# A change to a kernel

A Trainium2 kernel in raw Bass. Each change is traced through the code before it is run; then its result is given, and at the end why.

## The inputs

From the reference program:

~~~python
kernel_name = 'mk_prb_d1_jaxref_r8_9037d1'
_drawn_inputs = setup_inputs
def setup_inputs(seed: int=0):
    np.random.seed(seed)
    _w = jnp.asarray
    def _L0_attn_setup():
        import jax, jax.numpy as jnp
        import numpy as np
        EMBED_DIM = 128
        NUM_HEADS = 16
        HEAD_DIM = EMBED_DIM // NUM_HEADS
        BATCH = 2
        SEQ = 256
        NEG_INF = float('-inf')
        key = jax.random.key(seed)
        k1, k2, k3, k4, k5 = jax.random.split(key, 5)
        return {'query': jax.random.normal(k1, (BATCH, SEQ, EMBED_DIM), dtype=jnp.float32), 'key': jax.random.normal(k2, (BATCH, SEQ, EMBED_DIM), dtype=jnp.float32), 'value': jax.random.normal(k3, (BATCH, SEQ, EMBED_DIM), dtype=jnp.float32), 'in_proj_weight': jax.random.normal(k4, (3 * EMBED_DIM, EMBED_DIM), dtype=jnp.float32) * (1.0 / np.sqrt(EMBED_DIM)), 'out_proj_weight': jax.random.normal(k5, (EMBED_DIM, EMBED_DIM), dtype=jnp.float32) * (1.0 / np.sqrt(EMBED_DIM))}
    _L0_attn_in = _L0_attn_setup()
    def _L0_ffn_setup():
        import jax, jax.numpy as jnp
        import numpy as np
        H, I, E_ROUTED, TOP_K = (128, 352, 7, 2)
        B, S = (4, 256)
        def _expert(h, g, u, d):
            return jnp.einsum('...i,hi->...h', jax.nn.silu(h @ g.T) * (h @ u.T), d)
        key = jax.random.key(seed)
        ks = jax.random.split(key, 10)
        sc = 0.02
        return {'x': jax.random.normal(ks[0], (B, S, H), dtype=jnp.float32), 'sg': jax.random.normal(ks[1], (I, H), dtype=jnp.float32) * sc, 'su': jax.random.normal(ks[2], (I, H), dtype=jnp.float32) * sc, 'sd': jax.random.normal(ks[3], (H, I), dtype=jnp.float32) * sc, 'rg': jax.random.normal(ks[4], (E_ROUTED, I, H), dtype=jnp.float32) * sc, 'ru': jax.random.normal(ks[5], (E_ROUTED, I, H), dtype=jnp.float32) * sc, 'rd': jax.random.normal(ks[6], (E_ROUTED, H, I), dtype=jnp.float32) * sc, 'wr': jax.random.normal(ks[7], (E_ROUTED, H), dtype=jnp.float32) * sc, 'rb': jnp.zeros((E_ROUTED,), dtype=jnp.float32)}
    _L0_ffn_in = _L0_ffn_setup()
    _d = {'L0_attn_query': _L0_attn_in['query'], 'L0_attn_key': _L0_attn_in['key'], 'L0_attn_value': _L0_attn_in['value'], 'L0_attn_in_proj_weight': _L0_attn_in['in_proj_weight'], 'L0_attn_out_proj_weight': _L0_attn_in['out_proj_weight'], 'L0_ffn_sg': _L0_ffn_in['sg'], 'L0_ffn_su': _L0_ffn_in['su'], 'L0_ffn_sd': _L0_ffn_in['sd'], 'L0_ffn_rg': _L0_ffn_in['rg'], 'L0_ffn_ru': _L0_ffn_in['ru'], 'L0_ffn_rd': _L0_ffn_in['rd'], 'L0_ffn_wr': _L0_ffn_in['wr'], 'L0_ffn_rb': _L0_ffn_in['rb']}
    _x0 = _d['L0_attn_query']
    _d['L0_attn_query'] = jax.random.normal(jax.random.fold_in(jax.random.key(seed), 1), (16, 256, 128), dtype=_x0.dtype)
    del _x0
    return _d
def setup_inputs(seed=0):
    import zlib
    import numpy as np
    out = dict(_drawn_inputs(seed))
    spreads = {'L0_ffn_rb': (0.0, 0.8)}
    factors = {'L0_ffn_sg': 5.812,
     'L0_ffn_su': 5.644,
     'L0_ffn_sd': 5.678,
     'L0_ffn_rg': 8.0,
     'L0_ffn_ru': 8.0,
     'L0_ffn_rd': 8.0,
     'L0_ffn_wr': 8.0}
    for name, (base, spread) in spreads.items():
        noise = np.random.default_rng([zlib.crc32(name.encode()), seed]).standard_normal(out[name].shape)
        drawn = base * np.exp(spread * noise) if base else spread * noise
        out[name] = jnp.asarray(drawn.astype(out[name].dtype))
    for name, factor in factors.items():
        out[name] = (out[name] * factor).astype(out[name].dtype)
    return out
~~~

## The kernel

This version passes the check below. Parts that the changes do not touch are left out, as marked.

~~~python
from contextlib import ExitStack
import numpy as np
import concourse.bass as bass
from concourse import mybir
F32 = mybir.dt.float32
F32R = mybir.dt.float32r
BF16 = mybir.dt.bfloat16
I32 = mybir.dt.int32
U32 = mybir.dt.uint32
ALU = mybir.AluOpType
ACT = mybir.ActivationFunctionType
AX = mybir.AxisListType
NB, SEQ, EMB = 16, 256, 128
# ... lines 14 to 16 left out
TILES = NB * SEQ // 128
EXPERTS, INNER = 8, 352
ROUTED, TOPK = EXPERTS - 1, 2
TS = 512
# ... lines 21 to 24 left out
NR = NF + NH
NSH = NB * SEQ // TS
NT = NR + NSH
SUB = TS // 128
MT = 3
LIST = UNITS * HS
WHOLE = [r for r in range(NR) if r % 3 != 2 and r != NR - 1]
HALVES = [r for r in range(NR) if r not in WHOLE]
assert len(WHOLE) == NF and len(HALVES) == NH > ROUTED
def subs(r):
    return SUB if r in WHOLE else SUB // 2
def start(r):
    return TS * WHOLE.index(r) if r in WHOLE else TS * NF + HS * HALVES.index(r)
def scattered(r, ring):
    return sum(16 * subs(k) for k in range(r % ring, r + 1, ring))
EARLY = 2
def routed(i):
    return i - EARLY if EARLY <= i < EARLY + NR else None
def shared(i):
    return None if routed(i) is not None else i if i < EARLY else i - NR
def place(c):
    return c if c < EARLY else c + NR
def columns(i):
# ... lines 48 to 58 stand in the diff
    i, m = divmod(u, MT)
    if m == 2 and i - 1 in (EARLY + NR - 1, NT - 1):
        return i - 1
    if m == (1 - turning(i) if i < NT else 0) and i >= 2 and i - 2 not in (EARLY + NR - 1, NT - 1):
        return i - 2
    return None
def attention_parts(c):
    if c < 2:
        return None, 0
    if c < 4:
        return c - 2, MT * (place(c - 2) + 1)
    if c < 6:
        return None, MT * place(c - 4) + 1
    return c - 4, MT * (place(c - 4) + 1)
PARTS = {EARLY + r: EARLY + k for k, r in enumerate((12, 13, 15, 16))}
PARTS.update({place(4): 6, place(5): 7})
RESULT, ADDED, _n = {}, {}, 0
for _u in range(NT * MT + 3):
    if finished(_u) is not None and shared(finished(_u)) is not None:
        _n += 1
        RESULT[shared(finished(_u))] = _n
# ... lines 80 to 82 left out
def updated(c):
    return max(ADDED[c, k] for k in range(TOPK))
def before(c, n):
    return max([0] + [m for m in (RESULT[c], *(ADDED[c, k] for k in range(TOPK))) if m < n])
WB = 3 * 128
# ... lines 88 to 91 left out
GROUP = 4
NG = TILES // GROUP
NK = 6
ROW = EMB + 2
NXG, NYS, NYG = 7, 4, 4
# ... lines 97 to 101 left out
C_ID, C_MASK, C_LT, C_ONE, C_THR, C_IDX, C_TRI = 0, 128, 256, 384, 388, 404, 404 + 2 * NR
# ... lines 103 to 105 left out
S_IN, S_V, S_R, S_OUT, S_ALL = 0, 256, 384, 392, 520
HEAD = 384
PAIRS = ((0, 1), (2, 3))
def constants():
# ... lines 110 to 122 left out
    c[:, C_ROW:C_ROW + TILES] = t // SUB * TS + SUB * p[:, None] + t % SUB
# ... lines 124 to 133 left out
def build(nc, x_d, small_d, rb_d, w_d, const_d, out_d):
    with ExitStack() as ctx:
# ... lines 136 to 139 left out
        x_sb = sb("x_sb", [128, TILES, 128])
# ... lines 141 to 152 left out
        ident = const[:, C_ID:C_ID + 128]
        wd = nc.dram_tensor("wd", (EXPERTS * 128, 2 * WC), F32).ap()
        xs_d = nc.dram_tensor("xs", (LIST, ROW), F32).ap()
        ys_d = nc.dram_tensor("ys", (TOPK * NB * SEQ, EMB), F32).ap()
        qk_d = nc.dram_tensor("qk", (4 * HEADS * 32, 512), F32).ap()
        work = sb("work", [128, 5120])
        ring = sb("ring", [128, 5120], F32R)
        P = [work[:, 1536 * k:1536 * k + 1536] for k in range(2)]
# ... lines 161 to 186 left out
        ones = o_all[:, 1024:1024 + SUB * ROW]
# ... lines 188 to 199 left out
        xg = [xn_flat[:, SUB * ROW * k:SUB * ROW * (k + 1)].rearrange("p (j e) -> p j e", j=SUB) for k in range(NXG)]
        v_flat = v_all[:, :, :].rearrange("p t e -> p (t e)")
        yst = [v_flat[:, 512 * k:512 * k + 512] for k in range(NYS)]
        s_b = [v_flat[:, 2048 + 512 * k:2560 + 512 * k] for k in range(2)]
        hf = [v_flat[:, 3072 + 512 * k:3584 + 512 * k] for k in range(2)]
        ysb = [work[:, 4096 + 512 * k:4608 + 512 * k] for k in range(2)]
        yg = [[work[:, 1024 * a + 512 * k:1024 * a + 512 * k + 512].rearrange("p (j e) -> p j e", j=SUB)
               for k in range(TOPK)] for a in range(NYG)]
        fr = [ring[:, 512 * k:512 * k + 512] for k in range(10)]
        hh, hl = [qk_h[0], qk_l[0]], fr[4:6]
        xth, xtl = fr[1:3], [fr[3], fr[6]]
        def attention(c):
            k = attention_parts(c)[0]
            if k is None:
                return (fr[7], fr[9]) if c % 2 == 0 else (fr[8], fr[0])
            return xh_all[:, k * TS:(k + 1) * TS], xl_all[:, k * TS:(k + 1) * TS]
        ids = xn_all[:, :, EMB].bitcast(U32)
        gains = xn_all[:, :, EMB + 1]
        ps = ctx.enter_context(nc.psum_tensor("ps", [128, 8, 512], F32))
        S = [ps[:, h, 0:HEAD] for h in range(4)]
        T = [ps[:, 4 + h % 2, 0:HEAD] for h in range(4)]
        J, X = ps[:, 6, :], ps[:, 7, :]
        negm = ps[:, PAIRS[1][1], HEAD:HEAD + 8].rearrange("p (h t) -> p h t", t=2)
        TX = [ps[:, 4 + k, 0:256] for k in range(3)]
        VB = [ps[:, 4 + k, 0:272] for k in range(3)]
        G, U, Y = [ps[:, k, :] for k in (0, 1)], [ps[:, k, :] for k in (2, 3)], [ps[:, k, :] for k in (4, 5)]
        XT, YT = ps[:, 6, :], ps[:, 7, :]
        def ub(u):
            return Y[1] if u == 2 else U[u % 2]
# ... lines 229 to 235 left out
        names = ("pq pk hq hk lq lk S max0 max1 mhi mx Mt q4b ST ex sel PV OT T xc rc nm busy "
                 "xn xp xT xh xl V va lg tT oT wcp wlo wzg wsp rs var0 var rt rx selb id0 id1 cnts cnt pos tabs "
                 "split stz pad kzero kone mexp0 ones1 onesb vz v1 "
                 "G U s mul hh hl dn Yc YT yo xgT xth xtl oh ol ob out")
# ... lines 240 to 252 left out
        out_v = out_d.rearrange("b (s p) e -> p (b s) e", p=128)
# ... lines 254 to 281 left out
        def _(sp):
            for k in range(NG):
                part = slice(GROUP * k, GROUP * k + GROUP)
                sp.dma_start(x_sb[:, part, :], x_v[:, part, :]).then_inc(s_in[k], 16)
                if k == 0:
                    sp.dma_start(const[:, :], const_d).then_inc(s_cst, 16)
                    sp.dma_start(small[:, :], small_d).then_inc(s_sml, 16)
            sp.dma_start(rb[:, :], rb_d.partition_broadcast(128)).then_inc(s_rb, 16)
            def load_expert(e):
                if e >= 2:
                    sp.wait_ge(s["wsp"], e - 1)
                else:
                    sp.wait_ge(s["stz"], e + 1)
                whole, parts, _ = expert_loads(e)
                sp.dma_start(blocks[e % 2][:, 0:2, :, :], w_v[:, whole:whole + 2, :, :]).then_inc(s_wld[e % 2], 16)
                for t, a, z in parts:
                    sp.dma_start(blocks[e % 2][:, 2, 0:2, a:z], w_v[:, t, 0:2, a:z]).then_inc(s_wld[e % 2], 16)
                    sp.dma_start(blocks[e % 2][a:z, 2, 2, :], w_v[a:z, t, 2, :]).then_inc(s_wld[e % 2], 16)
            def store_expert(e):
                sp.wait_ge(s["wsp"], e + 1)
                sp.dma_start(wd[128 * e:128 * e + 128, :], wb[e % 3][:, :].bitcast(F32)).then_inc(s_wd[e % 3], 16)
            def heads_rows(b, r, a, z):
                rows = qk_d[b % 4 * 512:b % 4 * 512 + 512, a:z]
                return rows.rearrange("(g x) c -> g x c", x=32)[:, HD * r:HD * r + HD, :]
            sp.wait_ge(s["kzero"], 1)
            sp.wait_ge(s["kone"], 1)
            for b in range(4):
                sp.dma_start(heads_rows(b, 3, 0, 512), qk_f[:, :]).then_inc(s_one, 16)
            for n in STEPS:
                b, j = quad(n)
                if j == 2 and isb(b + 3):
                    sp.wait_ge(s["lq"], b + 4)
                    sp.wait_ge(s["lk"], b + 4)
                    if isb(b - 1):
                        sp.wait_ge(s["ST"], 8 * b)
                    hi, lo = qk_h[(b + 3) % 2], qk_l[(b + 3) % 2]
                    for r, q, k in ((0, hi, hi), (1, lo, hi), (2, hi, lo)):
                        for a, z, src in ((0, 512, q),) if q is k else ((0, 256, q), (256, 512, k)):
                            sp.dma_start(heads_rows(b + 3, r, a, z),
                                         src[:, a:z].bitcast(F32)).then_inc(s_qd[(b + 3) % 2], 16)
                if isq(n + NK):
                    m = n + NK
                    sp.wait_ge(s_qd[m // 4 % 2], stored(m // 4))
                    if isq(n):
                        sp.wait_ge(s["ST"], 2 * n + 2)
                    else:
                        sp.wait_ge(s_one, 64)
                    row = m // 4 % 4 * 512 + m % 4 * 128
                    sp.dma_start(qk4[m % NK].bitcast(F32), qk_d[row:row + 128, :]).then_inc(s_qk[m % NK], 16)
# ... lines 331 to 334 left out
                if n == -1:
                    sp.wait_ge(s["ones1"], 1)
                for k in range(emptied(n - 1), emptied(n)):
                    rows = xs_d[TS * k:TS * (k + 1), :].rearrange("(p j) e -> p (j e)", j=SUB)
                    sp.dma_start(rows, ones).then_inc(s_zero, 16)
            def load_weights(w):
                if w > NR + 1:
                    return
                if 1 <= w <= NR:
                    e = sp.value_load(etab[0:1, w - 1:w], min_val=0, max_val=ROUTED - 1)
                    rows = bass.ds(e * 128, 128)
                else:
                    rows = slice(ROUTED * 128, EXPERTS * 128)
                for m in range(MT):
                    if w >= 3:
                        sp.wait_ge(s["dn"], MT * (w - 4 + EARLY) + m + 1)
                    cols = slice(2 * WB * m, 2 * WB * (m + 1))
                    sp.dma_start(wb[w % 3][:, cols].bitcast(F32), wd[rows, cols]).then_inc(s_wb[w % 3][m], 16)
            def load_tokens(i):
                if i >= NR:
                    return
                if i >= NXG:
                    k = i - NXG
                    sp.wait_ge(s_ys[k % NYS], scattered(k, NYS))
                rows = xs_d[start(i):start(i) + 128 * subs(i), :].rearrange("(p j) e -> p j e", j=subs(i))
                sp.dma_start(xg[i % NXG][:, 0:subs(i), :], rows).then_inc(s_xg[i % NXG], 16)
            def load_results(c):
                if c >= NSH:
                    return
                if c >= NYG:
                    sp.wait_ge(s["ob"], updated(c - NYG))
                for k in range(TOPK):
                    row = k * NB * SEQ + TS * c
                    sp.dma_start(yg[c % NYG][k], ys_d[row:row + TS, :].rearrange("(p j) e -> p j e", j=SUB))\
                        .then_inc(s_yg[c % NYG], 16)
            sp.wait_ge(s["tabs"], 1)
            for k in range(3):
                sp.wait_ge(s_wd[k], 16 * len(range(k, EXPERTS, 3)))
            for w in range(3):
                load_weights(w)
            for sent_part in s_disp:
                sp.wait_ge(sent_part, TILES // 2 * 16)
            sp.wait_ge(s["lg"], NB)
            for r in range(3):
                load_tokens(r)
            for r in range(NR):
                load_tokens(r + 3)
                load_weights(r + 3)
            for r in range(NR - NYS, NR):
                sp.wait_ge(s_ys[r % NYS], scattered(r, NYS))
            for c in range(NYG):
# ... lines 386 to 394 stand in the diff
            pool.wait_ge(s_cst, 16)
            pool.tensor_copy(qk_f[:, 256:512], const[:, C_ONE:C_ONE + 1].to_broadcast([128, 256])).then_inc(s["kone"], 1)
            for buf in mexp:
                pool.memset(buf[:, :, :].bitcast(F32), 0.0).then_inc(s["mexp0"], 1)
            pool.memset(ones, 1.0).then_inc(s["ones1"], 1)
            for f in range(5, NB, 2):
                pool.wait_ge(s["rs"], f // 2 + 1)
                for t in (2 * f, 2 * f + 1):
                    last = pool.tensor_scalar(xn_all[:, t, 0:EMB], x_sb[:, t, :], mv[:, t, 0:1], rstd[:, t:t + 1],
                                              ALU.subtract, ALU.mult)
                last.then_inc(s["xp"], 1)
            for k, buf in enumerate(v_sb):
                pool.memset(buf, 0.0).then_inc(s["vz"], 1)
                pool.wait_ge(s["vz"], k + 1)
                pool.memset(buf[:, :, :, HD:HD + 1], 1.0).then_inc(s["v1"], 1)
            pool.memset(ones_b[:, :], 1.0).then_inc(s["onesb"], 1)
            def split_block(e, k):
                part, high, low = WB * k, 2 * WB * k, 2 * WB * k + WB
                if k == 0:
# ... lines 414 to 416 left out
                pool.tensor_copy(wb[e % 3][:, high:high + WB], stage[e % 2][:, part:part + WB]).then_inc(s["wcp"], 1)
                pool.wait_ge(s["wcp"], MT * e + k + 1)
                for c in range(0, WB, 128):
                    a, h, z = part + c, high + c, low + c
                    last = pool.tensor_tensor(wb[e % 3][:, z:z + 128], stage[e % 2][:, a:a + 128],
                                              wb[e % 3][:, h:h + 128].bitcast(F32), ALU.subtract)
                last.then_inc(s["wlo"], 1)
# ... lines 424 to 435 left out
            def sends(first, last):
                for m in range(first, last):
# ... lines 438 to 444 left out
            for n in STEPS:
                b, j = quad(n)
                between = max(sent(n - 1), sent(n) - 1)
                if isq(n):
                    for k, pair in enumerate(PAIRS[::-1]):
# ... lines 450 to 459 left out
            def attention_low(c, j):
                high, low = attention(c)
                part = slice(128 * j, 128 * j + 128)
                if j == 0:
                    pool.wait_ge(s["oh"], c + 1)
                last = pool.tensor_tensor(low[:, part], o_all[:, c * TS + 128 * j:c * TS + 128 * j + 128],
                                          high[:, part].bitcast(F32), ALU.subtract)
                if j == SUB - 1:
                    last.then_inc(s["ol"], 1)
            for c in range(EARLY):
                for j in range(SUB):
                    attention_low(c, j)
            for i in range(NR):
                pool.wait_ge(s["yo"], i + 1)
                for j in range(subs(i)):
                    if EARLY + i in PARTS:
                        attention_low(PARTS[EARLY + i], j)
                    row = xg[i % NXG][:, j, EMB:EMB + 1].bitcast(U32)
                    pool.indirect_dma_start(out=ys_d, out_offset=bass.IndirectOffsetOnAxis(ap=row, axis=0),
                                            in_=yst[i % NYS][:, EMB * j:EMB * j + EMB], in_offset=None,
                                            bounds_check=TOPK * NB * SEQ - 1, oob_is_err=False)\
                        .then_inc(s_ys[i % NYS], 16)
            for i in range(EARLY + NR, NT):
                if i in PARTS:
                    for j in range(SUB):
                        attention_low(PARTS[i], j)
        @block.scalar
        def _(act):
# ... lines 488 to 491 left out
            def deviations(k):
                act.wait_ge(s["var"], 2 * k + 2)
                part = slice(GROUP * k, GROUP * k + GROUP)
                act.activation(std[:, part], mv[:, part, 1], ACT.Sqrt, bias=eps[:, 0:1]).then_inc(s_std, 1)
            def values(f):
                act.wait_ge(s["V"], f + 1)
                both = VB[f % 3].rearrange("p (t c) -> p t c", t=2)
                act.activation(v_all[:, 2 * f:2 * f + 2, :], both[:, :, 0:128], ACT.Copy)
                act.activation(logit[:, :, 2 * f:2 * f + 2], both[:, :, 128:136].rearrange("p t e -> p e t"),
                               ACT.Copy).then_inc(s["lg"], 1)
            def queries(m):
                if isq(m):
# ... lines 504 to 506 left out
                    act.activation(q4b[m % 2], J[:, 0:256], ACT.Copy).then_inc(s["q4b"], 1)
            def unscaled(n):
# ... lines 509 to 513 left out
                act.activation(xo[c % 2][:, :, j, :, :], view[:, :, :, 0:HD + 1], ACT.Copy).then_inc(s["xc"], 1)
            def step(n):
# ... lines 516 to 518 left out
                if isq(n):
                    for k, pair in enumerate(PAIRS[::-1]):
# ... lines 521 to 525 left out
                        part = P[n % 2][:, HEAD * pair[0]:HEAD * pair[0] + 2 * HEAD]
                        act.activation(part.rearrange("p (k h q) -> p h k q", h=2, q=128),
# ... lines 528 to 531 left out
                if j in (0, 1) and isb(b + 3):
# ... lines 533 to 535 left out
                    act.activation(qk_h[(b + 3) % 2][:, 256 * j:256 * j + 256], side_out(n), ACT.Copy)\
                        .then_inc(s["hk" if j else "hq"], 1)
                c = turned(n)
                if c is not None:
# ... lines 540 to 544 left out
                    act.activation(o_all[:, c * SEQ:(c + 1) * SEQ], side_out(n), ACT.Copy).then_inc(s["oT"], 1)
                if n in N_COUNT:
                    k = N_COUNT.index(n)
                    act.wait_ge(s["cnts"], k + 1)
                    act.activation(rt_buf[:, 1 - k, 0:ROUTED * TILES], side_out(n)[:, 0:ROUTED * TILES], ACT.Copy)\
                        .then_inc(s["cnt"], 1)
                if isq(n - 1):
# ... lines 552 to 556 left out
                    act.activation(ot[:, :], J[:, 256:512], ACT.Copy).then_inc(s["OT"], 1)
                if n >= 0:
                    queries(n + 2)
                if j == 0 and isb(b):
# ... lines 561 to 564 left out
                    act.activation(v_sb[b % 2][:, :, :, 0:HD],
                                   v_all[:, 2 * b:2 * b + 2, :].rearrange("p s (h d) -> p s h d", h=HEADS), ACT.Copy)\
# ... lines 567 to 570 left out
                if n == NQ - 1:
                    load_table(2, ACT.Silu)
            deviations(0)
            deviations(1)
            def high_tokens(f):
                act.wait_ge(s["xT"], f + 1)
                act.activation(xh_all[:, f * SEQ:(f + 1) * SEQ], TX[f % 3], ACT.Copy).then_inc(s["xh"], 1)
            high_tokens(0)
            for f in range(NB):
                if f + 1 < NB:
                    high_tokens(f + 1)
                if f % 2 and f // 2 + 2 < NG:
                    deviations(f // 2 + 2)
                values(f)
                for n in FRONT.get(f, ()):
                    step(n)
            queries(0)
            load_table(1, ACT.Exp)
            def attention_high(c):
                if c >= EARLY:
                    act.wait_ge(s["dn"], attention_parts(c)[1])
                act.activation(attention(c)[0], o_all[:, c * TS:(c + 1) * TS], ACT.Copy).then_inc(s["oh"], 1)
            for n in range(NQ):
                step(n)
# ... lines 595 to 611 stand in the diff
                    return
                act.wait_ge(s["xgT"], r + 1)
                if r >= 2:
                    act.wait_ge(s["U"], MT * (i - 1))
# ... lines 616 to 626 stand in the diff
                sooner = m == 2 and finished(u) is not None
                if sooner:
                    result(i - 1)
                if u < NT * MT:
                    gate(u)
                if u == 0:
                    step(NQ)
                if u == 2:
                    step(NQ + 1)
                if u == 4:
                    step(NQ + 2)
                if i + 1 < NT and m == turning(i):
                    tokens_high(i + 1)
                if m == 0 and i in PARTS:
                    attention_high(PARTS[i])
                if m == 2 and i >= 1 and not sooner:
                    result(i - 1)
                if u < NT * MT:
                    high(u)
        @block.tensor
        def _(pe):
            def mm3(out, wh, wl, xh_, xl_, start, stop):
                pe.matmul(out, wh, xh_, start=start, stop=False, skip_group_check=True)
                pe.matmul(out, wh, xl_, start=False, stop=False, skip_group_check=True)
                return pe.matmul(out, wl, xh_, start=False, stop=stop, skip_group_check=True)
            def values(f):
# ... lines 653 to 655 left out
                for t in range(2):
                    cols = slice(f * SEQ + 128 * t, f * SEQ + 128 * t + 128)
                    for k, (lh, w) in enumerate(((xh_all, small_h), (xl_all, small_h), (xh_all, small_l))):
                        last = pe.matmul(VB[f % 3][:, 136 * t:136 * t + 136], lh[:, cols], w[:, S_V:S_R + 8],
                                         start=(t == 0 and k == 0), stop=(k == 2), skip_group_check=True)
                last.then_inc(s["V"], 1)
            def bank_read(n):
# ... lines 663 to 667 left out
                if turned(n) is not None:
# ... lines 669 to 671 left out
            def has_side(n):
                b, j = quad(n)
                return j in (0, 1) and isb(b + 3) or turned(n) is not None or n in N_COUNT
            def side(n):
                b, j = quad(n)
                out = side_out(n)
                if j in (0, 1) and isb(b + 3):
# ... lines 679 to 681 left out
                    cols, o = slice((b + 3) * SEQ, (b + 4) * SEQ), S_IN + 128 * j
                    mm3(out, small_h[:, o:o + 128], small_l[:, o:o + 128], xh_all[:, cols], xl_all[:, cols],
                        True, True).then_inc(s["pk" if j else "pq"], 1)
                c = turned(n)
                if c is not None:
                    pe.wait_ge(s["nm"], c + 1)
                    for t in range(2):
                        last = pe.transpose(out[:, 128 * t:128 * t + 128], on[c % 2][:, t, :], ident)
                    last.then_inc(s["tT"], 1)
                if n in N_COUNT:
# ... lines 692 to 694 left out
                    for k, choice in enumerate(chosen):
                        last = pe.matmul(out[:, 0:ROUTED * TILES], counted[:, :], choice, start=(k == 0),
                                         stop=(k == 1), skip_group_check=True)
                    last.then_inc(s["cnts"], 1)
            def rows_of(h):
                return slice(32 * h, 32 * h + 32)
# ... lines 701 to 716 left out
            def scores(n, half):
                m = n + 3
                (a, b), (c, d) = PAIRS[half], PAIRS[1 - half]
                if isq(m):
                    pe.wait_ge(s_qk[m % NK], m // NK * 16 + 16)
                    if m:
                        pe.wait_ge(s[("max0", "mx")[half]], m)
                if isq(n):
                    pe.wait_ge(s["q4b"], n + 1)
                    if n or half:
                        pe.wait_ge(s["ex"], 2 * n + half)
# ... lines 728 to 751 left out
            def sums(n):
# ... lines 753 to 761 left out
                for h in range(4):
                    last = pe.matmul(J[32 * h:32 * h + 32, 384:512], v_sb[b % 2][:, 1, 4 * j + h, :],
                                     p[:, h // 2, h % 2, 0, :], start=False, stop=True,
                                     skip_group_check=True)
                last.then_inc(s["PV"], 1)
            def step(n):
# ... lines 768 to 772 left out
                if isq(n - 2):
# ... lines 774 to 777 left out
                    for t in range(2):
                        last = pe.transpose(X[:, 128 * t:128 * t + 128], ot[:, 128 * t:128 * t + 128], ident)
                    last.then_inc(s["T"], 1)
# ... lines 781 to 791 left out
            def tokens_across(f):
# ... lines 793 to 800 left out
                for t in range(2):
                    last = pe.transpose(TX[f % 3][:, 128 * t:128 * t + 128], xn_all[:, 2 * f + t, 0:EMB], ident)
                last.then_inc(s["xT"], 1)
# ... lines 804 to 821 left out
                    idle(1 if f in FRONT else 3)
                for n in FRONT.get(f, ()):
                    if n == -3:
                        pe.wait_ge(s_prep, N_PREP)
                        pe.wait_ge(s["lq"], 2)
                        pe.wait_ge(s["lk"], 2)
                    step(n)
            pe.wait_ge(s["lg"], NB - 1)
            maxima(0)
            idle(2)
            pe.wait_ge(s["lg"], NB)
            def weights(u, k):
                a = 2 * WB * (u % MT) + 128 * k
                buf = wb[loaded(u // MT) % 3]
                return buf[:, a:a + 128], buf[:, a + WB:a + WB + 128]
            def weights_in(u):
                w = loaded(u // MT)
                pe.wait_ge(s_wb[w % 3][u % MT], 16 * (w // 3 + 1))
            def tokens(i):
                r, c = routed(i), shared(i)
# ... lines 842 to 850 stand in the diff
                if m == 0 and routed(i) is not None:
                    pe.wait_ge(s["xth"], routed(i) + 1)
                    pe.wait_ge(s["xtl"], routed(i) + 1)
# ... lines 854 to 864 stand in the diff
                    pe.wait_ge(s["max0"], NQ)
                    pe.wait_ge(s["mx"], NQ)
                    weights_in(0)
                    half(0, ub(0), 1, "U")
                if n == NQ - 2:
                    half(0, G[0], 0, "G")
                if n == NQ - 1:
                    weights_in(1)
                    half(1, ub(1), 1, "U")
                    half(1, G[1], 0, "G")
            def down(u):
                i, m = u // MT, u % MT
                z = columns(i)
                y = Y[i % 2][:, 0:z]
                if m == 0 and i >= 2:
                    pe.wait_ge(s["Yc"], i - 1)
                c = shared(i)
                if m == 0 and c is not None:
# ... lines 883 to 892 stand in the diff
                if r is None:
                    return
                pe.wait_ge(s_xg[r % NXG], 16 * (r // NXG + 1))
                if r:
                    pe.wait_ge(s["xtl"], r)
                for k in range(subs(r)):
# ... lines 899 to 913 stand in the diff
                    gate_up(u)
                if u == 2:
                    step(NQ + 1)
                if u == 4:
                    step(NQ + 2)
                    pe.wait_ge(s["OT"], NQ)
                    pe.wait_ge(s["q4b"], NQ)
                if i + 1 < NT and m == turning(i):
                    tokens_in(i + 1)
                if 2 <= u < NT * MT + 2:
                    down(u - 2)
                if u == MT + 2:
                    pe.wait_ge(s["xc"], NQ)
                    pe.wait_ge(s["oT"], NB)
                if finished(u) is not None:
                    result_out(finished(u))
        @block.vector
        def _(dve):
            def statistics(k):
                part = range(GROUP * k, GROUP * k + GROUP)
                dve.wait_ge(s_in[k], 16)
                for t in part:
                    last = dve.bn_stats(stats[:, t, :], x_sb[:, t, :])
                last.then_inc(s["var"], 1)
                dve.wait_ge(s["var"], 2 * k + 1)
                for t in part:
                    last = dve.bn_aggr(mv[:, t, :], stats[:, t, :])
                last.then_inc(s["var"], 1)
            def normal(k):
                part = slice(GROUP * k, GROUP * k + GROUP)
                dve.wait_ge(s_std, k + 1)
                dve.reciprocal(rstd[:, part], std[:, part]).then_inc(s["rs"], 1)
                dve.wait_ge(s["var"], 2 * k + 2)
                dve.wait_ge(s["rs"], k + 1)
                for f in (2 * k, 2 * k + 1):
                    if f >= 4 and f % 2:
                        continue
                    for t in (2 * f, 2 * f + 1):
                        last = dve.tensor_scalar(xn_all[:, t, 0:EMB], x_sb[:, t, :], mv[:, t, 0:1], rstd[:, t:t + 1],
                                                 ALU.subtract, ALU.mult)
                    last.then_inc(s["xn"], 1)
            def routing():
# ... lines 956 to 964 left out
                def summed(out, ap):
                    rt(dve.tensor_reduce(out, ap[:, 0:n, :].rearrange("p e t -> p t e"), AX.X, ALU.add))
# ... lines 967 to 973 left out
                rt(dve.tensor_tensor(a, logit[:, 0:n, :], rb[:, 0:n].unsqueeze(2).to_broadcast([128, n, TILES]), ALU.add))
                largest(r_s[:, 0, :], r_a)
                yield
                rt(dve.tensor_tensor(b, a, over(r_s[:, 0, :]), ALU.subtract))
                rt(dve.scalar_tensor_tensor(c, b, 0.0, falling, ALU.is_ge, ALU.mult))
# ... lines 979 to 985 left out
                rt(dve.scalar_tensor_tensor(b, first, -4.0, a, ALU.mult, ALU.add))
# ... lines 987 to 989 left out
                rt(dve.tensor_tensor(c, c, falling, ALU.mult))
# ... lines 991 to 1001 left out
                rt(dve.tensor_scalar(r_s[:, 1, :], r_s[:, 4, :], 1.0, None, ALU.add))
                rt(dve.reciprocal(gains, r_s[:, 1, :]))
                rt(dve.tensor_tensor(wt[:, :], r_s[:, 4, :], gains, ALU.mult))
                yield
                dve.wait_ge(s["cnt"], 1)
                rt(dve.tensor_tensor_scan(sums, counts, counts, 0.0, ALU.add, ALU.max))
                rt(dve.tensor_tensor(total, ends, past, ALU.subtract))
# ... lines 1009 to 1012 left out
                rt(dve.tensor_reduce(count2, rt_buf[:, 2, 0:16 * n].rearrange("p (e s k) -> p s e k", s=2, k=8),
                                     AX.X, ALU.add))
                yield
                rt(dve.tensor_tensor(odd, odd, pairs, ALU.subtract))
                tri = const[:, C_TRI:C_TRI + n * n].rearrange("p (e k) -> p e k", k=n)
                below = [rt_buf[:, 2, n * n * k:n * n * (k + 1)].rearrange("p (e k) -> p e k", k=n) for k in range(2)]
                for k, number in enumerate((odd, pairs)):
                    rt(dve.tensor_tensor(below[k], number.unsqueeze(1).to_broadcast([128, n, n]), tri, ALU.mult))
                yield
                rt(dve.tensor_reduce(ends2, rt_buf[:, 2, 0:2 * n * n].rearrange("p (s e k) -> p s e k", s=2, k=n),
                                     AX.X, ALU.add))
                rt(dve.tensor_tensor(begins2, ends2, count2, ALU.subtract))
                rt(dve.scalar_tensor_tensor(limit, pairs, float(TS), past, ALU.mult, ALU.add))
                yield
                rt(dve.tensor_scalar(other, odd_begins, -float(HS), float(HS * (UNITS - 1)), ALU.mult, ALU.add))
                rt(dve.scalar_tensor_tensor(shift, pair_ends, -float(TS), other, ALU.mult, ALU.add))
                rt(dve.scalar_tensor_tensor(pair_begins, pair_begins, float(TS), past, ALU.mult, ALU.subtract))
                yield
                dve.wait_ge(s["cnt"], 2)
                rt(dve.tensor_tensor(a, a, cum[:, 0:n, :], ALU.add))
                rt(dve.tensor_tensor(c, a, limit.unsqueeze(2).to_broadcast([128, n, TILES]), ALU.is_ge))
                yield
                rt(dve.tensor_tensor(c, c, shift.unsqueeze(2).to_broadcast([128, n, TILES]), ALU.mult))
                rt(dve.tensor_tensor(a, a, pair_begins.unsqueeze(2).to_broadcast([128, n, TILES]), ALU.add))
                yield
                rt(dve.tensor_tensor(a, a, c, ALU.add))
                rt(dve.tensor_tensor(c, a, first, ALU.mult))
                yield
                summed(r_s[:, 0, :], r_c)
                rt(dve.tensor_tensor(c, a, second, ALU.mult))
# ... lines 1043 to 1049 left out
                for k in range(2):
                    index = const[:, C_IDX + NR * k:C_IDX + NR * (k + 1)]
                    part = ended[:, NR * n * k:NR * n * (k + 1)].rearrange("p (i e) -> p i e", e=n)
                    rt(dve.tensor_tensor(part, index.unsqueeze(2).to_broadcast([128, NR, n]),
                                         r_e[:, 5 + k, 0:n].unsqueeze(1).to_broadcast([128, NR, n]), ALU.is_ge))
                yield
                rt(dve.tensor_reduce(rt_buf[:, 4, 0:2 * NR], ended.rearrange("p (i e) -> p i e", e=n), AX.X, ALU.add))
# ... lines 1057 to 1059 left out
            def scaled(c):
# ... lines 1061 to 1068 left out
                dve.tensor_tensor(on[c % 2][:, :, :].rearrange("p t (j d) -> p (t j) d", d=HD), sums[:, :, 0:HD],
                                  rden[:, :].unsqueeze(2).to_broadcast([128, 32, HD]), ALU.mult).then_inc(s["nm"], 1)
            route = routing()
            def step(n):
# ... lines 1073 to 1076 left out
                def maximum(half):
                    a, b = PAIRS[half]
                    dve.wait_ge(s["S"], 2 * m + half + 1)
                    if half == 0 and m:
                        dve.wait_ge(s["mx"], m)
                    dve.tensor_reduce(blockmax[:, a:b + 1, 0:3],
                                      ps[:, a:b + 1, 0:HEAD].rearrange("p h (k c) -> p h k c", c=128),
                                      AX.X, ALU.max).then_inc(s[("max0", "max1")[half]], 1)
                def negative():
# ... lines 1086 to 1096 left out
                    dve.tensor_tensor(slots[:, :, :, R_MAX + 1], negm, slots[:, :, :, R_MAX].bitcast(F32),
                                      ALU.subtract).then_inc(s["mx"], 1)
# ... lines 1099 to 1108 left out
                if j in (0, 1) and isb(b + 3):
# ... lines 1110 to 1112 left out
                    part = slice(256 * j, 256 * j + 256)
                    dve.tensor_tensor(qk_l[(b + 3) % 2][:, part], side_out(n), qk_h[(b + 3) % 2][:, part].bitcast(F32),
                                      ALU.subtract).then_inc(s["lk" if j else "lq"], 1)
# ... lines 1116 to 1119 left out
                if n in N_TURN:
# ... lines 1121 to 1123 left out
                    dve.tensor_scalar(ids[:, a:z], const[:, C_ROW + a:C_ROW + z], float(NB * SEQ), None, ALU.add)
# ... lines 1125 to 1132 left out
            def low_tokens(f):
                cols = slice(f * SEQ, (f + 1) * SEQ)
                dve.wait_ge(s["xh"], f + 1)
                dve.tensor_tensor(xl_all[:, cols], TX[f % 3], xh_all[:, cols].bitcast(F32), ALU.subtract)\
# ... lines 1137 to 1143 left out
            dve.tensor_tensor(small_l[:, :], small[:, :], small_h[:, :].bitcast(F32), ALU.subtract)\
                .then_inc(s["split"], 1)
            low_tokens(0)
            normal(1)
            for f in range(NB):
                if f + 1 < NB:
                    low_tokens(f + 1)
                k = f // 2 + 2
                if k < NG:
                    normal(k) if f % 2 else statistics(k)
                if f == 3:
                    for out, src in ((ident_r, ident), (mask_b, const[:, C_MASK:C_MASK + 128]),
                                     (lt_b, const[:, C_LT:C_LT + 128]), (ident_b, ident)):
                        dve.tensor_copy(out[:, :], src).then_inc(s_prep, 1)
                for n in FRONT.get(f, ()):
                    step(n)
            for n in range(NQ + 1):
                step(n)
            def tokens_low(i):
                r = routed(i)
                if r is None:
                    return
                dve.wait_ge(s["xth"], r + 1)
# ... lines 1167 to 1192 stand in the diff
                    weights = xg[r % NXG][:, 0:z, EMB + 1:ROW].to_broadcast([128, z, EMB])
                    dve.tensor_tensor(yst[r % NYS][:, 0:128 * z].rearrange("p (j e) -> p j e", j=z),
# ... lines 1195 to 1205 stand in the diff
                nonlocal updates
                rows = x_sb[:, SUB * c:SUB * c + SUB, :]
                dve.wait_ge(s_yg[c % NYG], 16 * TOPK * (c // NYG + 1))
                if before(c, ADDED[c, k]):
                    dve.wait_ge(s["ob"], before(c, ADDED[c, k]))
                dve.tensor_tensor(rows, yg[c % NYG][k], rows, ALU.add).then_inc(s["ob"], 1)
                updates += 1
                assert updates == ADDED[c, k]
            for u in range(NT * MT + 3):
                i, m = u // MT, u % MT
                if u == 2:
                    step(NQ + 1)
                if u < NT * MT:
                    product(u)
                if i + 1 < NT and m == turning(i):
                    tokens_low(i + 1)
                if finished(u) is not None:
                    result(finished(u))
                for c, k in added(u)[:1]:
                    add(c, k)
                if u < NT * MT:
                    low(u)
                for c, k in added(u)[1:]:
                    add(c, k)
def kernel(**inputs):
# ... lines 1231 to 1233 left out
    gate = np.concatenate([f["ffn_sg"][None], f["ffn_rg"]]).reshape(TPX, 128, EMB).transpose(2, 0, 1)
    up = np.concatenate([f["ffn_su"][None], f["ffn_ru"]]).reshape(TPX, 128, EMB).transpose(2, 0, 1)
    down = np.concatenate([f["ffn_sd"][None], f["ffn_rd"]]).transpose(0, 2, 1).reshape(TPX, 128, EMB)
# ... lines 1237 to 1248 left out
    out = nc.dram_tensor("out", (NB, SEQ, EMB), F32, kind="ExternalOutput").ap()
    build(nc, *aps, out)
    return run_bass_kernel_spmd(nc, [arrays], core_ids=[0]).results[0]["out"]
~~~

## The check

Each version is built for the chip and then run in the instruction-level simulator with its race detector on. The run must end, and the outputs must be finite and agree with the reference within bounds. A version can fail by a data race, a semaphore race, a deadlock, NaN or inf, wrong values, a read of memory that it has not written, or a refusal by the build. The simulator fills memory that was never written with NaN and refuses most reads of bytes that still belong to an earlier tile.

## Change 1, to the kernel above

~~~diff
--- before.py
+++ after.py
@@ -48,11 +48,13 @@
     return TS if routed(i) is None else 128 * subs(routed(i))
 def loaded(i):
     return 0 if i < EARLY else min(i - EARLY, NR) + 1
-ADDS = {6: [(0, 0)], 7: [(0, 1)], 8: [(1, 0)], 9: [(1, 1)], 10: [(2, 0)], 11: [(2, 1)], 12: [(3, 0)],
-        13: [(3, 1), (4, 0)], 14: [(4, 1)], 15: [(5, 0)], 16: [(5, 1), (6, 0)], 17: [(6, 1)], 18: [(7, 0)],
-        19: [(7, 1)]}
+ADDS = {6: [(0, 0)], 7: [(0, 1), (1, 0)], 8: [(1, 1)], 9: [(2, 0)], 10: [(2, 1), (3, 0)], 11: [(3, 1)], 12: [(4, 0)],
+        13: [(4, 1), (5, 0)], 14: [(5, 1)], 15: [(6, 0)], 16: [(6, 1), (7, 0)], 17: [(7, 1)]}
 def added(u):
     return ADDS.get(u - MT * (EARLY + NR), ())
+def pieces(u):
+    z = columns(u // MT)
+    return [(0, z)] if u < NT * MT - 1 else [(0, z // 2), (z // 2, z)]
 def turning(i):
     return 1 if columns(i) == TS else 0
 def finished(u):
@@ -386,9 +388,11 @@
                 load_results(c)
             for c in range(NSH):
                 load_results(c + NYG)
-                sp.wait_ge(s["ob"], max(RESULT[c], updated(c)))
-                sp.dma_start(out_v[:, SUB * c:SUB * c + SUB, :], x_sb[:, SUB * c:SUB * c + SUB, :]).then_inc(s["out"], 16)
-            sp.wait_ge(s["out"], NSH * 16)
+                for k, (a, z) in enumerate(pieces(MT * place(c) + MT - 1)):
+                    sp.wait_ge(s["ob"], max(RESULT[c], updated(c)) + k)
+                    part = slice(SUB * c + a // 128, SUB * c + z // 128)
+                    sp.dma_start(out_v[:, part, :], x_sb[:, part, :]).then_inc(s["out"], 16)
+            sp.wait_ge(s["out"], (NSH + 1) * 16)
         @block.gpsimd
         def _(pool):
             pool.memset(qk_f[:, 0:256], 0.0).then_inc(s["kzero"], 1)
@@ -595,17 +599,17 @@
                 if n in (NQ - 3, NQ - 2):
                     attention_high(n - NQ + 3)
             def gate(u):
-                act.wait_ge(s["G"], u + 1)
                 if u >= 2:
                     act.wait_ge(s["mul"], u - 1)
-                z = columns(u // MT)
-                act.activation(s_b[u % 2][:, 0:z], G[u % 2][:, 0:z], ACT.Silu).then_inc(s["s"], 1)
+                for k, (a, z) in enumerate(pieces(u)):
+                    act.wait_ge(s["G"], u + 1 + k)
+                    act.activation(s_b[u % 2][:, a:z], G[(u + k) % 2][:, a:z], ACT.Silu).then_inc(s["s"], 1)
             def high(u):
-                act.wait_ge(s["mul"], u + 1)
                 if u >= 2:
                     act.wait_ge(s["dn"], u - 1)
-                z = columns(u // MT)
-                act.activation(hh[u % 2][:, 0:z], hf[u % 2][:, 0:z], ACT.Copy).then_inc(s["hh"], 1)
+                for k, (a, z) in enumerate(pieces(u)):
+                    act.wait_ge(s["mul"], u + 1 + k)
+                    act.activation(hh[u % 2][:, a:z], hf[u % 2][:, a:z], ACT.Copy).then_inc(s["hh"], 1)
             def tokens_high(i):
                 r = routed(i)
                 if r is None:
@@ -616,11 +620,11 @@
                 z = columns(i)
                 act.activation(xth[r % 2][:, 0:z], XT[:, 0:z], ACT.Copy).then_inc(s["xth"], 1)
             def result(i):
-                act.wait_ge(s["dn"], MT * (i + 1))
                 if i >= 2:
                     act.wait_ge(s["YT"], i - 1)
-                z = columns(i)
-                act.activation(ysb[i % 2][:, 0:z], Y[i % 2][:, 0:z], ACT.Copy).then_inc(s["Yc"], 1)
+                act.wait_ge(s["dn"], MT * (i + 1))
+                for a, z in pieces(MT * i + MT - 1):
+                    act.activation(ysb[i % 2][:, a:z], Y[i % 2][:, a:z], ACT.Copy).then_inc(s["Yc"], 1)
             act.wait_ge(s["va"], NB)
             for u in range(NT * MT + 3):
                 i, m = u // MT, u % MT
@@ -842,9 +846,10 @@
                 if r is not None:
                     return xth[r % 2][:, 0:columns(i)], xtl[r % 2][:, 0:columns(i)]
                 return xh_all[:, c * TS:(c + 1) * TS], xl_all[:, c * TS:(c + 1) * TS]
-            def half(u, out, k, ev):
-                i = u // MT
-                mm3(out[:, 0:columns(i)], *weights(u, k), *tokens(i), True, True).then_inc(s[ev], 1)
+            def half(u, out, k, ev, piece=0):
+                a, z = pieces(u)[piece]
+                xh_, xl_ = tokens(u // MT)
+                mm3(out[:, a:z], *weights(u, k), xh_[:, a:z], xl_[:, a:z], True, True).then_inc(s[ev], 1)
             def gate_up(u):
                 i, m = u // MT, u % MT
                 weights_in(u)
@@ -854,11 +859,12 @@
                 if u == 2:
                     pe.wait_ge(s["ex"], 2 * NQ)
                     half(u, ub(u), 1, "U")
-                pe.wait_ge(s["s"], u - 1)
-                half(u, G[u % 2], 0, "G")
-                if u > 2:
-                    pe.wait_ge(s["mul"], u - 1)
-                    half(u, ub(u), 1, "U")
+                for piece in range(len(pieces(u))):
+                    pe.wait_ge(s["s"], u - 1 + piece)
+                    half(u, G[(u + piece) % 2], 0, "G", piece)
+                    if u > 2:
+                        pe.wait_ge(s["mul"], u - 1 + piece)
+                        half(u, ub(u + piece), 1, "U", piece)
             for n in range(NQ + 1):
                 step(n)
                 if n == NQ - 3:
@@ -883,10 +889,11 @@
                     pe.wait_ge(s["oh"], c + 1)
                     pe.wait_ge(s["ol"], c + 1)
                     mm3(y, small_h[:, S_OUT:S_OUT + 128], small_l[:, S_OUT:S_OUT + 128], *attention(c), True, False)
-                pe.wait_ge(s["hh"], u + 1)
-                pe.wait_ge(s["hl"], u + 1)
-                last = mm3(y, *weights(u, 2), hh[u % 2][:, 0:z], hl[u % 2][:, 0:z],
-                           m == 0 and c is None, m == MT - 1)
+                for k, (a, b) in enumerate(pieces(u)):
+                    pe.wait_ge(s["hh"], u + 1 + k)
+                    pe.wait_ge(s["hl"], u + 1 + k)
+                    last = mm3(y[:, a:b], *weights(u, 2), hh[u % 2][:, a:b], hl[u % 2][:, a:b],
+                               m == 0 and c is None, m == MT - 1)
                 last.then_inc(s["dn"], 1)
             def tokens_in(i):
                 r = routed(i)
@@ -899,15 +906,16 @@
                     last = pe.transpose(XT[:, 128 * k:128 * k + 128], xg[r % NXG][:, k, 0:EMB], ident)
                 last.then_inc(s["xgT"], 1)
             def result_out(i):
-                pe.wait_ge(s["Yc"], i + 1)
                 if i:
                     if routed(i - 1) is not None:
                         pe.wait_ge(s["yo"], routed(i - 1) + 1)
                     else:
                         pe.wait_ge(s["ob"], RESULT[shared(i - 1)])
-                for k in range(columns(i) // 128):
-                    last = pe.transpose(YT[:, 128 * k:128 * k + 128], ysb[i % 2][:, 128 * k:128 * k + 128], ident)
-                last.then_inc(s["YT"], 1)
+                for k, (a, z) in enumerate(pieces(MT * i + MT - 1)):
+                    pe.wait_ge(s["Yc"], i + 1 + k)
+                    for part in (slice(b, b + 128) for b in range(a, z, 128)):
+                        last = pe.transpose((YT, XT)[k][:, part], ysb[i % 2][:, part], ident)
+                    last.then_inc(s["YT"], 1)
             for u in range(NT * MT + 3):
                 i, m = u // MT, u % MT
                 if 2 <= u < NT * MT:
@@ -1167,26 +1175,27 @@
                 z = columns(i)
                 dve.tensor_tensor(xtl[r % 2][:, 0:z], XT[:, 0:z], xth[r % 2][:, 0:z].bitcast(F32), ALU.subtract).then_inc(s["xtl"], 1)
             def product(u):
-                dve.wait_ge(s["s"], u + 1)
-                dve.wait_ge(s["U"], u + 1)
                 if u >= 2:
                     dve.wait_ge(s["hh"], u - 1)
                     dve.wait_ge(s["hl"], u - 1)
-                z = columns(u // MT)
-                dve.tensor_tensor(hf[u % 2][:, 0:z], ub(u)[:, 0:z], s_b[u % 2][:, 0:z], ALU.mult).then_inc(s["mul"], 1)
+                for k, (a, z) in enumerate(pieces(u)):
+                    dve.wait_ge(s["s"], u + 1 + k)
+                    dve.wait_ge(s["U"], u + 1 + k)
+                    dve.tensor_tensor(hf[u % 2][:, a:z], ub(u + k)[:, a:z], s_b[u % 2][:, a:z], ALU.mult)\
+                        .then_inc(s["mul"], 1)
             def low(u):
-                dve.wait_ge(s["hh"], u + 1)
                 if u >= 2:
                     dve.wait_ge(s["dn"], u - 1)
-                z = columns(u // MT)
-                dve.tensor_tensor(hl[u % 2][:, 0:z], hf[u % 2][:, 0:z], hh[u % 2][:, 0:z].bitcast(F32),
-                                  ALU.subtract).then_inc(s["hl"], 1)
+                for k, (a, z) in enumerate(pieces(u)):
+                    dve.wait_ge(s["hh"], u + 1 + k)
+                    dve.tensor_tensor(hl[u % 2][:, a:z], hf[u % 2][:, a:z], hh[u % 2][:, a:z].bitcast(F32),
+                                      ALU.subtract).then_inc(s["hl"], 1)
             updates = 0
             def result(i):
                 nonlocal updates
                 r, c = routed(i), shared(i)
-                dve.wait_ge(s["YT"], i + 1)
                 if r is not None:
+                    dve.wait_ge(s["YT"], i + 1)
                     if r >= NYS:
                         dve.wait_ge(s_ys[r % NYS], scattered(r - NYS, NYS))
                     z = subs(r)
@@ -1195,11 +1204,13 @@
                                       YT[:, 0:128 * z].rearrange("p (j e) -> p j e", j=z), weights, ALU.mult)\
                         .then_inc(s["yo"], 1)
                 else:
-                    rows = x_sb[:, SUB * c:SUB * c + SUB, :]
                     if before(c, RESULT[c]):
                         dve.wait_ge(s["ob"], before(c, RESULT[c]))
-                    dve.tensor_tensor(rows, YT.rearrange("p (t e) -> p t e", t=SUB), rows, ALU.add)\
-                        .then_inc(s["ob"], 1)
+                    for k, (a, z) in enumerate(pieces(MT * i + MT - 1)):
+                        dve.wait_ge(s["YT"], i + 1 + k)
+                        rows = x_sb[:, SUB * c + a // 128:SUB * c + z // 128, :]
+                        dve.tensor_tensor(rows, (YT, XT)[k][:, a:z].rearrange("p (t e) -> p t e", e=EMB), rows, ALU.add)\
+                            .then_inc(s["ob"], 1)
                     updates += 1
                     assert updates == RESULT[c]
             def add(c, k):
~~~

### Trace

1. Hunks in order.
   - `ADDS`: the 16 adds are packed into offsets 6..17. New `pieces(u)` splits only `u == NT*MT-1`.
   - SP stores: one DMA per piece, waits `ob + k`, final `out` wait `(NSH+1)*16`.
   - ACT `gate`, `high`, `result`: per piece on `s_b`, `hh`, `ysb`; banks G, Y; semaphores `G`, `mul`, `s`, `hh`, `Yc`.
   - PE `half`, `gate_up`, `down`, `result_out`: per piece; banks G, U, Y, and XT (bank 6) beside YT (bank 7).
   - DVE `product`, `low`, `result`: per piece; `mul`, `hl`, `YT`, `ob`.

2. Sizes. NF and NH are in left-out lines, so offsets are taken from B = MT*(EARLY+NR). NSH = 8, two shared blocks come first and six last, so NT*MT = B+18 and the split u is B+17, with i = NT-1 and c = 7. `columns` is 512 there, so the pieces are (0,256) and (256,512). B+17 has the parity of NT*MT-1, and only the alternation matters: let e = u%2 and o = 1-e. Call L = u = NT*MT-1.

3. `ADDS` completeness. Offsets 6 to 17 hold (0,0),(0,1),(1,0),(1,1) through (7,0),(7,1), all 16 once. Do the numbers match DVE's order? DVE does the result, then `added(u)[:1]`, low, `added(u)[1:]`. The numbering lines for adds are left out, but `assert updates == ADDED[c, k]` and `assert updates == RESULT[c]` test them at build. At most two adds share a u, and their order is kept.

4. Can a packed add wait on a load that waits on DVE? SP runs load(c+4), then waits max(RESULT[c], updated(c)). Load 4 needs updated(0), offset 7; its first add is at 12. Load 5 needs updated(1), offset 8, and its add is at 13. Load 6 needs updated(2), offset 10, and its add is at 15. Load 7 needs updated(3), offset 11, and SP must first pass c=2, whose RESULT falls at offset 6 and updated at 10; its add is at 16. Every load is freed before DVE reaches the add. Slot reuse of `yg` is closed by `sp.wait_ge(s["ob"], updated(c - NYG))`, and `s_yg` is waited at the full 32 or 64.

5. Normal u. `pieces` gives one (0,z), k=0, so the split changes no wait value. `half(0, ub(0), 1, "U")` takes piece 0 and the full width. At u=2 the U half is still issued before the loop and `if u > 2` skips it inside.

6. `gate_up(L)`. Piece 0 waits s >= L-1 and mul >= L-1, writes G[e], U[e] columns 0:256, and takes G and U to L+1. Piece 1 writes G[o] columns 256:512. Is that bank still being read by gate(L-1)? It waits s >= L, the count that gate(L-1) itself produces. U[o] waits mul >= L, which product(L-1) produces. So ACT reads G[e] while PE writes G[o], and DVE reads U[e] while PE writes U[o]: different banks, which the Trainium skill's PSUM page allows between two engines.

7. Does the stronger wait in PE at L hang, since down(L-2) now comes after it? gate(L-1) needs G >= L, already issued at L-1. product(L-1) needs hh and hl >= L-2, from high(L-3) and low(L-3), whose dn waits are L-4. DVE before it runs low(L-2), which needs dn >= L-3: that is down(L-4), issued by PE at iteration L-2. ACT's high(L-2), ahead of gate(L-1), needs the same. Result i=NT-3 in DVE iteration L-2 needs `result_out` from PE iteration L-2 (m=0 there), also before L. No cycle.

8. ACT and DVE at L. gate waits mul >= L-1, so `s_b[e]` has been read by product(L-2). Pieces wait G >= L+1 and L+2, on G[e] and G[(L+1)%2] = G[o], matching PE. product waits s, U >= L+1+k and reads `ub(u + k)`, U[e] then U[o], the same column ranges. `hf[e]` reuse is closed by hh and hl >= L-1.
   high waits mul >= L+1+k and dn >= L-1; low waits hh >= L+1+k. ACT's high depends on product, DVE's low on high, and both products precede low, so order holds. ACT's result(NT-2) before high(L) waits dn for 3*(NT-1) = L-2, from down(L-3), issued at PE iteration L-1.

9. `down(L)` at PE iteration L+2: pieces wait hh, hl >= L+1+k. Both write Y[i%2] halves with start False, since m=2. Could the accumulate bits be clear? The group's first matmul covers all 512 columns with start True, and later starts are False, so both halves accumulate. One `dn` increment after the last piece gives L+1 = MT*NT, which result(NT-1) waits for. The first half has completed too: matmuls finish in program order by the TensorE page.

10. result(NT-1) on ACT at u = L+3 (m=2, `sooner`). It waits YT >= NT-2, i.e. result_out(NT-3), the last reader of the same `ysb` buffer. Yc becomes NT, then NT+1. The swap of the `YT` and `dn` waits changes nothing: both still precede the activation, and result_out(NT-3) sits earlier in PE than the awaited down.

11. `result_out(NT-1)`: waits ob >= RESULT[6], protecting YT, then Yc >= NT and NT+1. Transposes go to YT 0:256 and XT 256:512. Who last read XT? DVE's `xtl` and ACT's `xth` for routed NR-1; PE waited `xth` and `xtl` >= NR in `gate_up` of that block's m=0, long before. J in bank 6 was finished earlier still: later token transposes already reuse it. DVE reads bank 7 after YT >= NT while PE writes bank 6: distinct banks.

12. DVE result(NT-1): the rearrange of 256 columns with e=128 gives [128,2,128], equal to `x_sb[:, 28:30]` then `x_sb[:, 30:32]`. One input is PSUM, the other SBUF, legal. Before it, `before(7, RESULT[7])` orders add(7,1). `ob` goes to 24 and then 25 while `updates` counts 24; is any later target shifted? Block 7's result at L+3 is the last update, and adds end at L, so nothing follows.

13. SP: for c=7, u = MT*(NT-1)+2 = L gives two pieces with waits 24 and 25; parts are 28:30 and 30:32. Other c give one piece over SUB tiles. Nine DMAs raise `out` by 144 = (8+1)*16. The first store reads rows that piece 1 never writes.

14. Weighing: no count, bank, slot or range was found off. The riskiest new access is the last block's G[o]/U[o] write, closed by `pe.wait_ge(s["s"], u - 1 + piece)` and `pe.wait_ge(s["mul"], u - 1 + piece)`; next is XT as a second transpose target, closed by the earlier `xtl` wait. The forecast is a pass, the remaining doubt lying in left-out lines.

Verdict before the run: it passes the check (chance of passing: 93 in 100).

### Result

The version passed the check. It also gave the right result on a Trainium2 chip.

## Why change 1 passed

A near version failed with a data race:

~~~text
PsumBankConflict: PSUM bank conflict (core 0): Activation READ(ps) and the earlier PE WRITE(ps) both use PSUM bank 0, partitions 0-31, and nothing orders them: the earlier instruction is PE instruction #3458 and engine Activation is only synchronized with PE instructions through #3452.
Prior Instruction I-9473 :  PE Matmult out=[dt.float32@ps_set+256:[[4096, 128], [1, 256]]] in=[dt.float32r@sb_xh_all_set+3840:[[4096, 128], [1, 256]], dt.float32r@sb_wb0_set+1920:[[2304, 128], [1, 128]]] start_tensor_calc=False stop_tensor_calc=True tile_size=(128, 128) tile_position=(0, 0)  update:S[s_G]++1
[cut]
~~~

From that version to this one (the hunks that bear on the fault; 4 others are left out):

~~~diff
--- before.py
+++ after.py
@@ -604,5 +604,5 @@
                 for k, (a, z) in enumerate(pieces(u)):
                     act.wait_ge(s["G"], u + 1 + k)
-                    act.activation(s_b[u % 2][:, a:z], G[u % 2][:, a:z], ACT.Silu).then_inc(s["s"], 1)
+                    act.activation(s_b[u % 2][:, a:z], G[(u + k) % 2][:, a:z], ACT.Silu).then_inc(s["s"], 1)
             def high(u):
                 if u >= 2:
@@ -860,10 +860,10 @@
                     pe.wait_ge(s["ex"], 2 * NQ)
                     half(u, ub(u), 1, "U")
-                pe.wait_ge(s["s"], u - 1)
                 for piece in range(len(pieces(u))):
-                    half(u, G[u % 2], 0, "G", piece)
+                    pe.wait_ge(s["s"], u - 1 + piece)
+                    half(u, G[(u + piece) % 2], 0, "G", piece)
                     if u > 2:
-                        pe.wait_ge(s["mul"], u - 1)
-                        half(u, ub(u), 1, "U", piece)
+                        pe.wait_ge(s["mul"], u - 1 + piece)
+                        half(u, ub(u + piece), 1, "U", piece)
             for n in range(NQ + 1):
                 step(n)
@@ -1182,5 +1182,5 @@
                     dve.wait_ge(s["s"], u + 1 + k)
                     dve.wait_ge(s["U"], u + 1 + k)
-                    dve.tensor_tensor(hf[u % 2][:, a:z], ub(u)[:, a:z], s_b[u % 2][:, a:z], ALU.mult)\
+                    dve.tensor_tensor(hf[u % 2][:, a:z], ub(u + k)[:, a:z], s_b[u % 2][:, a:z], ALU.mult)\
                         .then_inc(s["mul"], 1)
             def low(u):
~~~

At the last u each product is split at column 256, so PE fills piece 1 while ACT and DVE read piece 0. What keeps this right is the bank alternation: `half(u, G[(u + piece) % 2], 0, "G", piece)`, matched by ACT's `G[(u + k) % 2][:, a:z]`. Its guard `pe.wait_ge(s["s"], u - 1 + piece)` makes piece 1 wait until gate of the previous u has read that other bank.

The near version kept both pieces in `G[u % 2]`. Its message names a PE write at `ps_set+256`, 256 columns wide, in bank 0, incrementing `s_G`. The moving operand is `xh_all+3840`, which is 7*512+256. The weights are `wb0+1920`, which is 768*2+384, the low part for m = 2. So this is the third matmul of piece 1. ACT was synchronized through #3452, likely the end of piece 0's G. #3458 is six matmuls later: three for U, three for G. The ACT read is likely piece 0's Silu.

The deciding rule, in the Trainium skill's PSUM page, is that disjoint columns of one bank and quadrant still collide; the message likewise names the conflict by bank and partitions. `ub(u)` against `ub(u + k)` carries the same risk for DVE; that pair alone is not run.

The trace in hindsight. The forecast was right. Step 6 decided it: piece 1 goes to `G[o]` and `U[o]`, freed by s >= L and mul >= L; step 8 matched the readers to those banks. Recounts agree: 16 adds, split at B+17, `ob` ending at 25, nine stores giving 144. The message puts the split u in bank 0, so e = 0. Step 3 leaned on left-out numbering lines plus the printed asserts, and step 11 on earlier users of bank 6 that are partly left out; the passing run settles both for the simulator, and the chip run gave a right result.

To carry over. When a matmul output is split into column pieces so that its readers can start earlier, check that the next piece goes to another PSUM bank than the one being read, that every reader uses the same alternation, and that the wait frees the other bank's previous reader.
